# A change to a kernel

A Trainium2 kernel in raw Bass for eight cores. Each change is traced through the code before it is run; then its result is given, and at the end why.

## The inputs

From the reference program:

~~~python
kernel_name = 'mk_sandwich_d1_jaxref_1024_8fa582'
~~~

The reference program's inputs, by name, type and shape, before any split over the cores:

~~~text
L0_attn_x: float32 [8, 4096, 1024]
L0_ffn_slot_init: float32 [64, 1024]
L0_ffn_w1: float32 [2048, 512]
L0_ffn_b1: float32 [512]
L0_ffn_w2: float32 [512, 64]
L0_ffn_b2: float32 [64]
L0_ffn_tau: float32 [1]
L0_ffn_Wih: float32 [3072, 1024]
L0_ffn_Whh: float32 [3072, 1024]
L0_ffn_bih: float32 [3072]
L0_ffn_bhh: float32 [3072]
L0_ffn_wq: float32 [1024, 256]
L0_ffn_bq: float32 [256]
L0_ffn_wk: float32 [1024, 256]
L0_ffn_bk: float32 [256]
L0_ffn_wv: float32 [1024, 1024]
L0_ffn_bv: float32 [1024]
L0_ffn_ln_g: float32 [1024]
L0_ffn_ln_b: float32 [1024]
L0_ffn_wvp: float32 [1024, 1024]
L0_ffn_bvp: float32 [1024]
L0_ffn_wo: float32 [1024, 1024]
L0_ffn_bo: float32 [1024]
~~~

## The kernel

This version passes the check below.

~~~python
import numpy as np
import ml_dtypes
import concourse.bass as bass
import concourse.mybir as mybir
from concourse.bass_utils import run_bass_kernel_spmd
from contextlib import ExitStack
F32 = mybir.dt.float32
BF16 = mybir.dt.bfloat16
AF = mybir.ActivationFunctionType
OP = mybir.AluOpType
AX = mybir.AxisListType.X
P = 128
NT = 32
NP = NT // 2
D = 1024
H = 512
NS = 64
DQ = 256
EPS = 1e-5
ROOT_EPS = EPS ** 0.5
NCORES = 8
NX1 = 5
NPAIRED = 12
NX3 = 8
GC = 4
NW = 3
NSP = 4
NMID = 3
NCHUNK = 52
NG = NCHUNK // GC
ROWS = ("bhr", "bhz", "bhn", "bir", "biz", "bin", "bv", "bvp", "g", "b", "bo")
NROW = 2 * len(ROWS)
SELECT = {"r": ("bhr", "bir"), "z": ("bhz", "biz"), "hn": ("bhn",), "in": ("bin",), "bv": ("bv",),
          "bvp": ("bvp",), "g": ("g",), "b": ("b",), "bo0": 0, "bo1": 1}
NSEL = len(SELECT)
def _build():
    nc = bass.Bass("TRN2", target_bir_lowering=False, dynamic_dma_scratch_size=4096)
    def din(name, shp, dt=F32):
        return nc.dram_tensor(name, shp, dt, kind="ExternalInput").ap()
    x_d = din("x", [NT * P, D])
    out_d = nc.dram_tensor("out", [NT * P, D], F32, kind="ExternalOutput").ap()
    w1a_d = din("w1a", [GC, P, D])
    w1b_d = din("w1b", [GC, P, D])
    w2_d = din("w2", [P, 4 * NS])
    b1_d = din("b1", [H])
    b2_d = din("b2", [NS])
    tau_d = din("tau", [1])
    st_d = din("slotT", [P, 8 * NS])
    spk_d = din("slotP", [P, H])
    whh_d = din("whh", [3, 2, GC, P, D])
    wmid_d = din("wmid", [NG, GC, P, D])
    x2_d = nc.dram_tensor("x2", [2 * NSP * P, D], F32, kind="Internal").ap()
    rows_d = din("rows", [NROW, H])
    bqk_d = din("bqk", [P, 4])
    cmat_d = din("c_mat", [P, 4 * P], BF16)
    ce2_d = din("c_e2", [P, NT])
    cps_d = din("c_ps", [P, P])
    csel_d = din("c_sel", [NS, NSEL * P], BF16)
    x_r = x_d.rearrange("(j p) c -> p j c", p=P)
    out_r = out_d.rearrange("(j p) c -> p j c", p=P)
    x2_r = x2_d.rearrange("(j p) c -> p j c", p=P)
    def row(ap, n, parts):
        return ap.rearrange("(o j) -> o j", o=1).broadcast_to((parts, n))
    es = ExitStack()
    with es:
        sbt = lambda name, shp, dt=F32: es.enter_context(nc.sbuf_tensor(name, shp, dt))
        sem = lambda name: es.enter_context(nc.semaphore(name))
        sb_x = sbt("sb_x", [P, NT * D])
        cmat = sbt("cmat", [P, 4 * P], BF16)
        c_e2 = sbt("ce2", [P, NT])
        alpha = sbt("alpha", [P, NT * NS], BF16)
        gh = sbt("gh", [P, 3 * H])
        sT = sbt("sT", [P, 8 * NS], BF16)
        w2 = sbt("w2_s", [P, 4 * NS], BF16)
        b2b = sbt("b2b", [P, NS])
        mv = sbt("mv", [P, NT * 2])
        nm = sbt("nm", [P, NT])
        r1 = sbt("r1", [P, NT])
        sq = sbt("sqs", [P, NT])
        s2 = sq
        vr = sbt("vr", [P, NT])
        r3 = vr
        half = sbt("half", [P, 4])
        nb = sbt("nb", [P, NT])
        tmp = sbt("tmp", [P, 8])
        smT = sbt("smT", [P, 8], BF16)
        smf = sbt("smf", [P, 8])
        crow = sbt("crow", [P, H], BF16)
        brow = sbt("brow", [NS, H], BF16)
        csel = sbt("csel", [NS, NSEL * P], BF16)
        tau = sbt("tau_s", [P, 1])
        itau = sbt("itau", [P, 1])
        dnr = mv[:, 0:1]
        bn6 = sbt("bn6", [P, 24])
        bqk = sbt("bqk_s", [P, 4])
        wsl = sbt("wsl", [P, NW * GC * D], BF16)
        x1b = sbt("x1b", [P, NX1 * D], BF16)
        tri, upr, one, eye = (cmat[:, k * P:(k + 1) * P] for k in range(4))
        R0 = es.enter_context(nc.psum_tensor("R0", [P, D], F32))
        R1 = es.enter_context(nc.psum_tensor("R1", [P, D], F32))
        R2 = es.enter_context(nc.psum_tensor("R2", [P, D], F32))
        R3 = es.enter_context(nc.psum_tensor("R3", [P, D], F32))
        RR = [R0, R1, R2, R3]
        SI = R2[:, 0:H]
        XB = R2[:, H:D].bitcast(BF16)
        BA = R3[:, 0:H]
        BB = R3[:, H:D]
        SPARE = R0[:, H:D]
        DN = R1[:, 0:1]
        ea = ExitStack()
        sba = lambda name, shp, dt=F32: ea.enter_context(nc.sbuf_tensor(name, shp, dt))
        w1a = sba("w1a_s", [P, 8 * H], BF16)
        junk = sba("junk", [P, 2 * D], BF16)
        xT = sba("xT", [P, 2 * 8 * 2 * P], BF16)
        htb = sba("htb", [P, 4 * 2 * P], BF16)
        x3b = sba("x3b_s", [P, NX3 * D], BF16)
        db = sba("db", [P, 4 * NS])
        eb = db
        m8 = sba("m8", [P, 16])
        zb = sba("zb", [P, 4])
        rz = sba("rz", [P, 4])
        ea.close()
        w1b = x3b[:, 4 * D:4 * D + 8 * H]
        rowf = x3b[0:NS, 3 * D:4 * D].bitcast(F32)
        b1r = xT[0:NS, 8 * 2 * P:12 * 2 * P].bitcast(F32)
        xtail = sb_x[:, 24 * D:32 * D].bitcast(BF16)
        whh_at = (xtail[:, 0:8 * D], xtail[:, 8 * D:16 * D], wsl[:])
        em = ExitStack()
        sbm = lambda name, shp, dt=F32: em.enter_context(nc.sbuf_tensor(name, shp, dt))
        msl = sbm("msl", [P, NMID * GC * D], BF16)
        spk = x1b[:, 4 * D:5 * D].bitcast(F32)
        c_ps = sbm("cps", [P, P])
        aT = sbm("aT", [P, NP * P], BF16)
        siT = sbm("siT", [P, H], BF16)
        svd = sbm("svd", [P, D], BF16)
        snb = svd[:, 0:H]
        snT = svd[:, H:D]
        vb = siT
        svT = x1b[:, 4 * D:5 * D]
        svf = wsl[:, 8 * D:10 * D].bitcast(F32)
        qd = sbm("qd", [P, 2 * P], BF16)
        kTs = sbm("kTs", [P, 2 * NS], BF16)
        ebd = sbm("ebd", [P, P], BF16)
        ebT = sbm("ebT", [P, P], BF16)
        sm = sbm("smx", [P, 16])
        st3 = sbm("st3", [P, 4])
        em.close()
        pr = gh[:, 0:H]
        pz = gh[:, H:D]
        hn = gh[:, D:D + H]
        yv = pr
        def xs(j):
            return sb_x[:, j * D:(j + 1) * D]
        def x1s(j):
            return x1b[:, (j % NX1) * D:(j % NX1 + 1) * D]
        def x3s(j):
            return x3b[:, (j % NX3) * D:(j % NX3 + 1) * D]
        def pair(p):
            return sb_x[:, 2 * p * D:2 * (p + 1) * D]
        def slot(g):
            if NW <= g < NW + NSP:
                return pair(g - NW).bitcast(BF16)
            ten, k = ((wsl, g) if g < NW else (x1b, 0) if g == 7 else (msl, g - 8) if g < 11 else (wsl, g - 11))
            return ten[:, k * GC * D:(k + 1) * GC * D]
        def wch(c):
            return slot(c // GC)[:, (c % GC) * D:(c % GC + 1) * D]
        xTv = xT[:].rearrange("p (u c t k) -> p u c t k", u=2, t=2, k=P)
        s_xin = {a: sem(f"xin{a}") for a in (0, 1, *range(2, NT, 2))}
        s_wm = [sem(f"wm{g}") for g in range(NG)]
        s_whh = [[sem(f"whh{g}{u}") for u in range(2)] for g in range(3)]
        s_spill = [sem(f"spill{p}") for p in range(NSP)]
        s_back = [sem(f"back{p}") for p in range(NSP)]
        s_rows = [sem(f"rows{k}") for k in range(2)]
        (s_st, s_w1a, s_w1b, s_w2, s_cmat, s_e2, s_tau, s_b1, s_b2, s_sel, s_bqk, s_spk, s_ps, s_out) = (
            sem(f"d_{n}") for n in ("st", "w1a", "w1b", "w2", "cmat", "e2", "tau", "b1", "b2", "sel", "bqk",
                                    "spk", "ps", "out"))
        s_set, s_r1, s_s2, s_r3, s_x3 = (sem(n) for n in ("set", "r1", "s2", "r3", "x3"))
        s_x1 = [sem("x1even"), sem("x1odd")]
        s_bn, s_agg, s_var, s_x2, s_xT = (sem(n) for n in ("bn", "agg", "var", "x2", "xT"))
        s_log, s_top, s_low, s_dist, s_wgt, s_al = (sem(n) for n in ("log", "top", "low", "dist", "wgt", "al"))
        s_smT, s_bhi, s_brow, s_itau, s_csum, s_crow = (
            sem(n) for n in ("smT", "bhi", "brow", "itau", "csum", "crow"))
        s_cum, s_tr, s_hA, s_hB, s_lg, s_si, s_gate, s_c0 = (
            sem(n) for n in ("cum", "tr", "hA", "hB", "lg", "si", "gate", "c0"))
        s_sqc, s_sqx, s_gA, s_gB, s_exp, s_gh = (
            sem(n) for n in ("sqc", "sqx", "gA", "gB", "exp", "gh"))
        (s_dn, s_siT0, s_pr, s_pz, s_pn, s_alT, s_snT0, s_qk, s_sc, s_pv, s_ebT0, s_sco, s_gb, s_psm, s_yT0, s_pvp, s_svT0,
         s_po) = (sem("m_" + n) for n in ("dn", "siT0", "pr", "pz", "pn", "alT", "snT0", "qk", "sc", "pv", "ebT0", "sco",
                                          "gb", "psm", "yT0", "pvp", "svT0", "po"))
        (s_siT, s_ebd0, s_gates, s_snT, s_qk1, s_soft, s_norm, s_yT, s_svT, s_mean, s_svd0) = (
            sem("m_" + n) for n in ("siT", "ebd0", "gates", "snT", "qk1", "soft", "norm", "yT", "svT", "mean", "svd0"))
        (s_tr_r, s_tr_z, s_tr_n, s_aT, s_eb, s_vb, s_svb, s_svT1, s_svf, s_svd1, s_yrs) = (
            sem("m_" + n) for n in ("tanh_r", "tanh_z", "tanh_n", "aT", "eb", "vb", "svb", "svT1", "svf", "svd1",
                                    "yrs"))
        s_tp, s_tq, s_tv, s_ts, s_tf = (sem("t_" + n) for n in ("prod", "sqr", "var", "scale", "sum"))
        def group(j):
            return j // 2 if j < NPAIRED else NPAIRED // 2 + (j - NPAIRED) // 4
        def group_size(j):
            return (2 if j % 2 else 0) if j < NPAIRED else (4 if j % 4 == 3 else 0)
        def xin(j):
            return s_xin[j if j < 2 else j - j % 2]
        FIRST, LAST = -4, NP + 6
        SPILL_AT = {4: 0, 5: 1, 6: 2, 7: 3}
        LOAD_AT = {8: (2,), 10: (0, 1), 11: (3,), 12: (4,), 13: (5,), 14: (6,)}
        GATE_AT = {5: 0, 7: 1, 9: 2}
        turns = list(range(2 * NSP, NT)) + list(range(2 * NSP))
        def by4(ap):
            return ap.rearrange("p (t s) -> p t s", s=NS)
        def sp_program(s):
            def load_x(a, n):
                s.dma_start(out=sb_x[:, a * D:(a + n) * D].rearrange("p (j c) -> p j c", c=D),
                            in_=x_r[:, a:a + n, :]).then_inc(s_xin[a], 16)
            load_x(0, 1)
            load_x(1, 1)
            load_x(2, 2)
            load_x(4, 2)
            load_x(6, 2)
            s.wait_ge(s_w1a, 16)
            load_x(8, 2)
            s.wait_ge(s_w1b, 16)
            for a in range(10, 24, 2):
                load_x(a, 2)
            for i in range(FIRST, LAST):
                if i == NP:
                    s.dma_start(out=bqk[:], in_=bqk_d).then_inc(s_bqk, 16)
                    s.wait_ge(s_cum, NT)
                    s.dma_start(out=spk, in_=spk_d).then_inc(s_spk, 16)
                if i in SPILL_AT:
                    p = SPILL_AT[i]
                    s.wait_ge(s_x2, 2 * p + 2)
                    s.dma_start(out=x2_r[:, 2 * p:2 * p + 2, :],
                                in_=pair(p).rearrange("p (j c) -> p j c", c=D)).then_inc(s_spill[p], 16)
                if i in GATE_AT and GATE_AT[i] < 2:
                    g = GATE_AT[i]
                    s.wait_ge(s_gate, g + 1)
                    load_x(24 + 4 * g, 2)
                    load_x(26 + 4 * g, 2)
            s.wait_ge(s_al, NP // 2)
            s.wait_ge(s_si, NT)
            s.wait_ge(s_sqx, NT)
            s.dma_start(out=c_ps[:], in_=cps_d).then_inc(s_ps, 16)
            for p in range(NSP):
                s.wait_ge(s_spill[p], 16)
                if p == 0:
                    s.wait_ge(s_pz, 2)
                elif p < 3:
                    s.wait_ge(s_pn, p)
                else:
                    s.wait_ge(s_qk, 1)
                s.wait_ge(s_wm[12], 16)
                s.dma_start(out=pair(p).rearrange("p (j c) -> p j c", c=D),
                            in_=x2_r[:, 2 * p:2 * p + 2, :]).then_inc(s_back[p], 16)
            for u, j in enumerate(turns):
                s.wait_ge(s_tf, u + 1)
                s.dma_start(out=out_r[:, j, :], in_=xs(j)).then_inc(s_out, 16)
            s.wait_ge(s_out, 16 * NT)
        def pool_program(g):
            def load(name_sem, out, in_):
                g.dma_start(out=out, in_=in_).then_inc(name_sem, 16)
            def load_group(name_sem, out, in_):
                load(name_sem, out.rearrange("p (k c) -> p k c", c=D), in_.rearrange("k p c -> p k c"))
            def load_whh(n):
                for u in range(2):
                    load_group(s_whh[n][u], whh_at[n][:, u * GC * D:(u + 1) * GC * D], whh_d[n, u])
            def stats_pow(j):
                n = group_size(j)
                if n:
                    a = j - n + 1
                    g.wait_ge(s_var, group(j) + 1)
                    g.tensor_tensor(r1[:, a:j + 1], r1[:, a:j + 1], half[:, 0:n], op=OP.pow).then_inc(s_r1, 1)
            def make_x1(j):
                if not 0 <= j < NT:
                    return
                if j % (2 if j < NPAIRED else 4) == 0:
                    g.wait_ge(s_r1, group(j) + 1)
                if j >= NX1:
                    g.wait_ge(s_cum, j - NX1 + 3)
                g.tensor_scalar(x1s(j), xs(j), nm[:, j:j + 1], r1[:, j:j + 1],
                                op0=OP.add, op1=OP.mult).then_inc(s_x1[j % 2], 1)
            def scale2(j):
                if not 0 <= j < NT:
                    return
                g.wait_ge(s_sqc, j + 1)
                g.tensor_tensor(s2[:, j:j + 1], s2[:, j:j + 1], half[:, 0:1], op=OP.pow).then_inc(s_s2, 1)
            def make_x3(j):
                if not 0 <= j < NT:
                    return
                g.wait_ge(s_sqx, j + 1)
                g.tensor_tensor(r3[:, j:j + 1], r3[:, j:j + 1], half[:, 0:1], op=OP.pow).then_inc(s_r3, 1)
                g.wait_ge(s_r3, j + 1)
                if j == 3:
                    g.wait_ge(s_brow, 2)
                if j == 4:
                    g.wait_ge(s_c0, 1)
                if j >= NX3:
                    g.wait_ge(s_si, j - NX3 + 1)
                g.tensor_scalar(x3s(j), xs(j), nm[:, j:j + 1], r3[:, j:j + 1],
                                op0=OP.add, op1=OP.mult).then_inc(s_x3, 1)
            load(s_st, sT[:], st_d)
            g.memset(rowf, 0.0).then_inc(s_set, 1)
            g.memset(half[:], -0.5).then_inc(s_set, 1)
            g.memset(crow[:], 0.0).then_inc(s_set, 1)
            g.memset(brow[:], 0.0).then_inc(s_set, 1)
            g.wait_ge(s_xin[1], 16)
            load_group(s_w1a, w1a[:], w1a_d)
            load_group(s_w1b, w1b, w1b_d)
            load(s_w2, w2[:], w2_d)
            load_whh(0)
            g.wait_ge(s_set, 4)
            for i in range(FIRST, LAST):
                if i == 0:
                    load_whh(1)
                if i == 2:
                    load_whh(2)
                for n in LOAD_AT.get(i, ()):
                    p = n - NW
                    if p >= 0:
                        g.wait_ge(s_spill[p], 16)
                        g.wait_ge(s_sqx, 2 * p + 2)
                        g.wait_ge(s_x3, 2 * p + 2)
                    elif n < 2:
                        g.wait_ge(s_gate, 3)
                    load_group(s_wm[n], slot(n), wmid_d[n])
                if i == NP:
                    g.wait_ge(s_cum, NT)
                    load_group(s_wm[7], slot(7), wmid_d[7])
                make_x1(2 * i + 1)
                scale2(2 * i)
                if 2 * i + 4 >= NPAIRED and 2 * i + 7 < NT and i > 4:
                    stats_pow(2 * i + 6)
                make_x3(2 * i - 2)
                make_x3(2 * i - 1)
                scale2(2 * i + 1)
                if i > 4 and 2 * i + 7 < NT:
                    stats_pow(2 * i + 7)
                if i <= 4 and 2 * i + 4 >= 0:
                    stats_pow(2 * i + 5 if i < 4 else 2 * i + 7)
                make_x1(2 * i + 4)
            g.wait_ge(s_hA, NP)
            load_group(s_wm[8], slot(8), wmid_d[8])
            g.wait_ge(s_lg, NP)
            load_group(s_wm[9], slot(9), wmid_d[9])
            g.wait_ge(s_si, NT)
            load_group(s_wm[10], slot(10), wmid_d[10])
            for n in (11, 12):
                g.wait_ge(s_pr, n - 10)
                load_group(s_wm[n], slot(n), wmid_d[n])
            g.wait_ge(s_norm, 8)
            g.tensor_tensor(sm[:, 10:11], sm[:, 9:10], half[:, 0:1], op=OP.pow).then_inc(s_yrs, 1)
            for u, j in enumerate(turns):
                g.wait_ge(s_tq, u + 1)
                g.tensor_scalar(s2[:, j:j + 1], sq[:, j:j + 1], EPS, 1.0, op0=OP.add, op1=OP.mult).then_inc(s_tv, 1)
                g.wait_ge(s_tv, u + 1)
                g.tensor_tensor(s2[:, j:j + 1], s2[:, j:j + 1], half[:, 0:1], op=OP.pow).then_inc(s_ts, 1)
        def dve_program(v):
            def stats(j):
                b = bn6[:, (j % 2) * 12:(j % 2) * 12 + 12]
                v.wait_ge(xin(j), 16)
                v.bn_stats(b[:, 0:6], sb_x[:, j * D:j * D + H])
                v.bn_stats(b[:, 6:12], sb_x[:, j * D + H:(j + 1) * D]).then_inc(s_bn, 1)
                v.wait_ge(s_bn, j + 1)
                v.bn_aggr(mv[:, 2 * j:2 * j + 2], b).then_inc(s_agg, 1)
                n = group_size(j)
                if n:
                    a = j - n + 1
                    mvp = mv[:, 2 * a:2 * j + 2].rearrange("p (t k) -> p t k", k=2)
                    v.wait_ge(s_agg, j + 1)
                    v.tensor_scalar(nm[:, a:j + 1], mvp[:, :, 0], -1.0, None, op0=OP.mult)
                    v.tensor_scalar(nb[:, a:j + 1], mvp[:, :, 0], -1.0 / 32.0, ROOT_EPS / 32.0,
                                    op0=OP.mult, op1=OP.add)
                    v.tensor_scalar(r1[:, a:j + 1], mvp[:, :, 1], EPS, None, op0=OP.add).then_inc(s_var, 1)
            def make_x2(j):
                if not 0 <= j < NT:
                    return
                v.wait_ge(s_s2, j + 1)
                v.scalar_tensor_tensor(xs(j), RR[j % 2][:], s2[:, j:j + 1], xs(j),
                                       op0=OP.mult, op1=OP.add).then_inc(s_x2, 1)
            def evac_t(j):
                if not 0 <= j < NT:
                    return
                v.wait_ge(s_tr, j + 1)
                v.tensor_copy(xTv[:, j // 2 % 2, :, j % 2, :],
                              XB.rearrange("p (c k) -> p c k", k=P)).then_inc(s_xT, 1)
            def top(i):
                if not 0 <= i < NP:
                    return
                lg = BA[:, 0:2 * NS]
                o = (i % 2) * 2 * NS
                v.wait_ge(s_lg, i + 1)
                if i == 0:
                    v.wait_ge(s_b2, 16)
                v.tensor_tensor(by4(lg), by4(lg), b2b[:].unsqueeze(1).broadcast_to((P, 2, NS)),
                                op=OP.add).then_inc(s_log, 1)
                v.wait_ge(s_log, i + 1)
                for t2 in range(2):
                    v.max(out=m8[:, 8 * t2:8 * t2 + 8], in_=lg[:, t2 * NS:(t2 + 1) * NS]).then_inc(s_top, 1)
                for t2 in range(2):
                    v.wait_ge(s_top, 2 * i + t2 + 1)
                    v.tensor_scalar(db[:, o + t2 * NS:o + (t2 + 1) * NS], lg[:, t2 * NS:(t2 + 1) * NS],
                                    m8[:, 8 * t2 + 7:8 * t2 + 8], -1e30, op0=OP.is_lt, op1=OP.mult).then_inc(s_low, 1)
                for t2 in range(2):
                    v.wait_ge(s_low, 2 * i + t2 + 1)
                    v.scalar_tensor_tensor(db[:, o + t2 * NS:o + (t2 + 1) * NS], lg[:, t2 * NS:(t2 + 1) * NS],
                                           m8[:, 8 * t2:8 * t2 + 1], db[:, o + t2 * NS:o + (t2 + 1) * NS],
                                           op0=OP.subtract, op1=OP.add).then_inc(s_dist, 1)
            def weigh(i):
                if not (0 <= i < NP and i % 2):
                    return
                k = i // 2
                v.wait_ge(s_exp, k + 1)
                v.tensor_reduce(zb[:], by4(eb[:]), axis=AX, op=OP.add).then_inc(s_wgt, 1)
                v.wait_ge(s_wgt, 2 * k + 1)
                v.reciprocal(rz[:], zb[:]).then_inc(s_wgt, 1)
                v.wait_ge(s_wgt, 2 * k + 2)
                v.tensor_tensor(by4(alpha[:, 4 * k * NS:4 * (k + 1) * NS]), by4(eb[:]),
                                rz[:].unsqueeze(2).broadcast_to((P, 4, NS)), op=OP.mult).then_inc(s_al, 1)
            def slot_mean():
                v.wait_ge(s_st, 16)
                v.tensor_reduce(smf[:], by4(sT[:]), axis=AX, op=OP.add).then_inc(s_smT, 1)
                v.wait_ge(s_smT, 1)
                v.tensor_scalar(smT[:], smf[:], 1.0 / NS, None, op0=OP.mult).then_inc(s_smT, 1)
            def bias_rows():
                v.wait_ge(s_set, 4)
                v.wait_ge(s_rows[0], 16)
                v.wait_ge(s_rows[1], 16)
                v.tensor_copy(brow[0:32, :], rowf[0:32, :]).then_inc(s_brow, 1)
                v.tensor_copy(htb[32:64, H:D], rowf[32:64, :]).then_inc(s_bhi, 1)
                v.wait_ge(s_bhi, 1)
                v.tensor_tensor(brow[32:64, :], rowf[32:64, :], htb[32:64, H:D],
                                op=OP.subtract).then_inc(s_brow, 1)
            def tau_row():
                v.wait_ge(s_tau, 16)
                v.tensor_reduce(tmp[:, 0:1], tau[:], axis=AX, op=OP.max,
                                apply_absolute_value=True).then_inc(s_itau, 1)
                v.wait_ge(s_itau, 1)
                v.tensor_scalar(tmp[:, 1:2], tmp[:, 0:1], 0.1, None, op0=OP.add).then_inc(s_itau, 1)
                v.wait_ge(s_itau, 2)
                v.reciprocal(itau[:], tmp[:, 1:2]).then_inc(s_itau, 1)
            def const_row():
                v.wait_ge(s_c0, 1)
                v.wait_ge(s_b1, 16)
                v.tensor_tensor(b1r, SI[0:NS, :], b1r, op=OP.add).then_inc(s_csum, 1)
                v.wait_ge(s_csum, 1)
                v.tensor_copy(crow[0:1, :], b1r[0:1, :]).then_inc(s_crow, 1)
                v.tensor_copy(htb[32:33, 0:H], b1r[32:33, :]).then_inc(s_csum, 1)
                v.wait_ge(s_csum, 2)
                v.tensor_tensor(crow[32:33, :], b1r[32:33, :], htb[32:33, 0:H],
                                op=OP.subtract).then_inc(s_crow, 1)
            for i in range(FIRST, LAST):
                if i == 0:
                    slot_mean()
                    bias_rows()
                    tau_row()
                if i == 2:
                    const_row()
                weigh(i - 4)
                if i == 4:
                    stats(12)
                if i > 4 and 2 * i + 6 < NT:
                    stats(2 * i + 6)
                evac_t(2 * i - 3)
                make_x2(2 * i)
                top(i - 3)
                if i == 4:
                    stats(13)
                if i > 4 and 2 * i + 7 < NT:
                    stats(2 * i + 7)
                if -2 <= i < 4:
                    stats(2 * i + 4)
                    stats(2 * i + 5)
                if i == 4:
                    stats(14)
                    stats(15)
                evac_t(2 * i - 2)
                make_x2(2 * i + 1)
            v.wait_ge(s_dn, 2)
            v.tensor_scalar(dnr, DN, 1e-8, None, op0=OP.add).then_inc(s_siT, 1)
            v.wait_ge(s_siT, 1)
            v.reciprocal(dnr, dnr).then_inc(s_siT, 1)
            v.wait_ge(s_siT, 2)
            v.wait_ge(s_si, NT)
            v.wait_ge(s_sqx, NT)
            v.tensor_scalar(snb, SI, dnr, None, op0=OP.mult).then_inc(s_siT, 1)
            def turned(dst, dup=1):
                xv = XB[:, 0:4 * P].rearrange("p (k h s) -> p k h s", h=2, s=NS)
                return dst.rearrange("p (h k u s) -> p k h u s", h=2, k=4, u=dup)[:, :, :, 0, :], xv
            v.memset(ebd[:], 0.0).then_inc(s_ebd0, 1)
            v.wait_ge(s_siT0, 1)
            v.tensor_copy(*turned(siT[:])).then_inc(s_siT, 1)
            v.wait_ge(s_pr, 2)
            v.wait_ge(s_gh, 3)
            v.tensor_tensor(pr, BA, pr, op=OP.add).then_inc(s_gates, 1)
            v.wait_ge(s_tr_r, 1)
            v.scalar_tensor_tensor(hn, pr, 1.0, hn, op0=OP.add, op1=OP.mult).then_inc(s_gates, 1)
            v.wait_ge(s_pz, 2)
            v.tensor_tensor(pz, BB, pz, op=OP.add).then_inc(s_gates, 1)
            v.wait_ge(s_pn, 2)
            v.wait_ge(s_gates, 2)
            v.scalar_tensor_tensor(hn, hn, 0.5, R0[:, 0:H], op0=OP.mult, op1=OP.add).then_inc(s_gates, 1)
            v.wait_ge(s_tr_z, 1)
            v.tensor_scalar(pr, pz, -0.5, 0.5, op0=OP.mult, op1=OP.add).then_inc(s_gates, 1)
            v.wait_ge(s_spk, 16)
            v.scalar_tensor_tensor(spk, pz, 1.0, spk, op0=OP.add, op1=OP.mult).then_inc(s_gates, 1)
            v.wait_ge(s_tr_n, 1)
            v.wait_ge(s_gates, 5)
            v.tensor_tensor(hn, hn, pr, op=OP.mult).then_inc(s_gates, 1)
            v.wait_ge(s_gates, 7)
            v.scalar_tensor_tensor(snb, spk, 0.5, hn, op0=OP.mult, op1=OP.add).then_inc(s_gates, 1)
            v.wait_ge(s_gates, 8)
            v.scalar_tensor_tensor(hn, spk, 0.5, hn, op0=OP.mult, op1=OP.add).then_inc(s_gates, 1)
            v.wait_ge(s_snT0, 1)
            v.tensor_copy(*turned(snT)).then_inc(s_snT, 1)
            v.wait_ge(s_qk, 1)
            v.wait_ge(s_bqk, 16)
            for k in range(2):
                v.tensor_scalar(qd[:, k * P:(k + 1) * P].rearrange("p (u s) -> p u s", s=NS),
                                R0[:, k * NS:(k + 1) * NS].unsqueeze(1).broadcast_to((P, 2, NS)), bqk[:, k:k + 1],
                                1.0 / 16.0, op0=OP.add, op1=OP.mult).then_inc(s_qk1, 1)
                v.tensor_scalar(kTs[:, k * NS:(k + 1) * NS], R0[:, (2 + k) * NS:(3 + k) * NS], bqk[:, 2 + k:3 + k],
                                None, op0=OP.add).then_inc(s_qk1, 1)
            v.wait_ge(s_sc, 1)
            v.tensor_reduce(sm[:, 0:1], R1[:, H:H + NS], axis=AX, op=OP.max).then_inc(s_soft, 1)
            v.wait_ge(s_soft, 1)
            v.tensor_scalar(sm[:, 1:2], sm[:, 0:1], -1.0, None, op0=OP.mult).then_inc(s_soft, 1)
            v.wait_ge(s_eb, 2)
            v.reciprocal(sm[:, 3:4], sm[:, 2:3]).then_inc(s_soft, 1)
            v.wait_ge(s_ebT0, 1)
            v.tensor_copy(ebT[:], XB[:, 0:P]).then_inc(s_soft, 1)
            v.wait_ge(s_sco, 1)
            v.wait_ge(s_soft, 3)
            v.wait_ge(s_gates, 9)
            v.scalar_tensor_tensor(yv, BB, sm[:, 3:4], hn, op0=OP.mult, op1=OP.add).then_inc(s_norm, 1)
            v.wait_ge(s_norm, 1)
            v.bn_stats(bn6[:, 0:6], yv).then_inc(s_norm, 1)
            v.wait_ge(s_norm, 2)
            v.bn_aggr(st3[:, 0:2], bn6[:, 0:6]).then_inc(s_norm, 1)
            v.wait_ge(s_norm, 3)
            v.tensor_tensor(st3[:, 2:3], st3[:, 0:1], st3[:, 0:1], op=OP.mult).then_inc(s_norm, 1)
            v.wait_ge(s_psm, 1)
            v.tensor_copy(sm[:, 4:7], R1[:, H:H + 3]).then_inc(s_norm, 1)
            v.wait_ge(s_norm, 5)
            v.tensor_scalar(sm[:, 7:8], sm[:, 4:5], -1.0, None, op0=OP.mult).then_inc(s_norm, 1)
            v.wait_ge(s_norm, 6)
            v.scalar_tensor_tensor(sm[:, 8:9], sm[:, 4:5], sm[:, 7:8], sm[:, 6:7],
                                   op0=OP.mult, op1=OP.add).then_inc(s_norm, 1)
            v.wait_ge(s_norm, 7)
            v.scalar_tensor_tensor(sm[:, 9:10], sm[:, 5:6], EPS, sm[:, 8:9],
                                   op0=OP.add, op1=OP.add).then_inc(s_norm, 1)
            v.wait_ge(s_gb, 2)
            v.scalar_tensor_tensor(yv, yv, sm[:, 7:8], SI, op0=OP.add, op1=OP.mult).then_inc(s_norm, 1)
            v.wait_ge(s_norm, 9)
            v.wait_ge(s_yrs, 1)
            v.scalar_tensor_tensor(snb, yv, sm[:, 10:11], R1[:, 0:H], op0=OP.mult, op1=OP.add).then_inc(s_norm, 1)
            v.wait_ge(s_yT0, 1)
            v.tensor_copy(*turned(siT[:])).then_inc(s_yT, 1)
            v.wait_ge(s_svT0, 1)
            v.tensor_copy(*turned(svT, 2)).then_inc(s_svT, 1)
            v.wait_ge(s_svf, 2)
            v.tensor_scalar(sm[:, 13:14], sm[:, 11:12], sm[:, 12:13], -1.0 / D,
                            op0=OP.add, op1=OP.mult).then_inc(s_mean, 1)
            v.wait_ge(s_mean, 1)
            v.tensor_scalar(svd[:, 0:H], svf[:, 0:H], sm[:, 13:14], None, op0=OP.add).then_inc(s_svd0, 1)
            for u, j in enumerate(turns):
                v.wait_ge(s_ts, u + 1)
                if j < 2 * NSP and j % 2 == 0:
                    v.wait_ge(s_back[j // 2], 16)
                v.scalar_tensor_tensor(xs(j), RR[u % 4][:], s2[:, j:j + 1], xs(j),
                                       op0=OP.mult, op1=OP.add).then_inc(s_tf, 1)
        def act_program(a):
            def load(name_sem, out, in_):
                a.dma_start(out=out, in_=in_).then_inc(name_sem, 16)
            def sq_c(j):
                if not 0 <= j < NT:
                    return
                if j == 0:
                    a.wait_ge(s_e2, 16)
                else:
                    a.wait_ge(s_sqc, j)
                a.wait_ge(s_cum, j + 1)
                a.activation(junk[:, 0:D], RR[j % 2][:], AF.Square, scale=1.0 / 32.0, bias=c_e2[:, j:j + 1],
                             accum_out=sq[:, j:j + 1]).then_inc(s_sqc, 1)
            def sq_x(j):
                if not 0 <= j < NT:
                    return
                a.wait_ge(s_x2, j + 1)
                if j:
                    a.wait_ge(s_sqx, j)
                a.activation(junk[:, D:2 * D], xs(j), AF.Square, scale=1.0 / 32.0, bias=nb[:, j:j + 1],
                             accum_out=vr[:, j:j + 1]).then_inc(s_sqx, 1)
            def gelu_a(i):
                if 0 <= i < NP:
                    a.wait_ge(s_hA, i + 1)
                    a.activation(htb[:, 0:H], BA, AF.Gelu).then_inc(s_gA, 1)
            def gelu_b(i):
                if 0 <= i < NP:
                    a.wait_ge(s_hB, i + 1)
                    a.activation(htb[:, H:D], BB, AF.Gelu).then_inc(s_gB, 1)
            def exps(i):
                if not (0 <= i < NP and i % 2):
                    return
                k = i // 2
                a.preload_act_table(AF.Exp)
                if k == 0:
                    a.wait_ge(s_itau, 3)
                a.wait_ge(s_dist, 4 * k + 4)
                a.activation(eb[:], db[:], AF.Exp, scale=itau[:]).then_inc(s_exp, 1)
                if k < NT // 4 - 1:
                    a.preload_act_table(AF.Gelu)
            load(s_cmat, cmat[:], cmat_d)
            load(s_e2, c_e2[:], ce2_d)
            a.wait_ge(s_set, 1)
            for k, o in enumerate((0, 32)):
                load(s_rows[k], rowf[o:o + NROW, :], rows_d)
            a.wait_ge(s_xin[0], 16)
            load(s_tau, tau[:], row(tau_d, 1, P))
            load(s_b1, b1r, row(b1_d, H, NS))
            load(s_b2, b2b[:], row(b2_d, NS, P))
            a.wait_ge(s_xin[2], 16)
            load(s_sel, csel[:], csel_d)
            a.preload_act_table(AF.Gelu)
            for i in range(FIRST, LAST):
                sq_c(2 * i)
                gelu_b(i - 3)
                if i in GATE_AT:
                    n = GATE_AT[i]
                    a.wait_ge(s_gate, n + 1)
                    a.activation(gh[:, n * H:(n + 1) * H], BB, AF.Identity).then_inc(s_gh, 1)
                gelu_a(i - 3)
                sq_x(2 * i - 1)
                sq_c(2 * i + 1)
                sq_x(2 * i)
                exps(i - 3)
            a.wait_ge(s_al, NP // 2)
            a.preload_act_table(AF.Exp)
            a.wait_ge(s_gates, 1)
            a.activation(pr, pr, AF.Tanh, scale=0.5).then_inc(s_tr_r, 1)
            a.wait_ge(s_gates, 3)
            a.activation(pz, pz, AF.Tanh, scale=0.5).then_inc(s_tr_z, 1)
            a.wait_ge(s_gates, 4)
            a.activation(hn, hn, AF.Tanh).then_inc(s_tr_n, 1)
            def keep_alpha_t(q):
                a.wait_ge(s_alT, q + 1)
                a.activation(aT[:, 4 * q * P:4 * (q + 1) * P], SPARE.bitcast(BF16)[:, 0:4 * P],
                             AF.Identity).then_inc(s_aT, 1)
            keep_alpha_t(0)
            keep_alpha_t(1)
            keep_alpha_t(2)
            a.wait_ge(s_soft, 2)
            for h in range(2):
                a.activation(ebd[h * NS:(h + 1) * NS, h * NS:(h + 1) * NS], R1[h * NS:(h + 1) * NS, H:H + NS], AF.Exp,
                             bias=sm[h * NS:(h + 1) * NS, 1:2],
                             accum_out=sm[h * NS:(h + 1) * NS, 2:3]).then_inc(s_eb, 1)
            keep_alpha_t(3)
            a.wait_ge(s_pv, 2)
            a.activation(vb[:], BA, AF.Identity).then_inc(s_vb, 1)
            a.wait_ge(s_pvp, 2)
            a.activation(vb[:], BA, AF.Identity).then_inc(s_svb, 1)
            a.wait_ge(s_svT, 1)
            a.activation(svT.rearrange("p (h k u s) -> p k h u s", h=2, k=4, u=2)[:, :, :, 1, :],
                         XB[:, 0:4 * P].rearrange("p (k h s) -> p k h s", h=2, s=NS), AF.Identity).then_inc(s_svT1, 1)
            for h in range(2):
                a.wait_ge(s_po, h + 1)
                a.activation(svf[:, h * H:(h + 1) * H], R0[:, h * H:(h + 1) * H], AF.Identity,
                             accum_out=sm[:, 11 + h:12 + h]).then_inc(s_svf, 1)
            a.wait_ge(s_mean, 1)
            a.activation(svd[:, H:D], svf[:, H:D], AF.Identity, bias=sm[:, 13:14]).then_inc(s_svd1, 1)
            for u, j in enumerate(turns):
                a.wait_ge(s_tp, u + 1)
                if u:
                    a.wait_ge(s_tq, u)
                a.activation(svT, RR[u % 4][:], AF.Square, scale=1.0 / 32.0,
                             accum_out=sq[:, j:j + 1]).then_inc(s_tq, 1)
        def pe_program(e):
            def cumsum(j):
                if not 0 <= j < NT:
                    return
                R = RR[j % 2]
                if j >= 2:
                    e.wait_ge(s_x2, j - 1)
                    for h in range(2):
                        e.matmul(R[:, h * H:(h + 1) * H], upr, x1s(j - 2)[:, h * H:(h + 1) * H],
                                 start=False, stop=False, skip_group_check=True)
                if j >= 1:
                    for h in range(2):
                        e.matmul(R[:, h * H:(h + 1) * H], one, x1s(j - 1)[:, h * H:(h + 1) * H],
                                 start=(j == 1), stop=False, skip_group_check=True)
                else:
                    e.wait_ge(s_cmat, 16)
                e.wait_ge(s_x1[j % 2], j // 2 + 1)
                e.matmul(R[:, 0:H], tri, x1s(j)[:, 0:H], start=(j == 0), stop=True, skip_group_check=True)
                e.matmul(R[:, H:D], tri, x1s(j)[:, H:D], start=(j == 0), stop=True,
                         skip_group_check=True).then_inc(s_cum, 1)
            def trans(j):
                if not 0 <= j < NT:
                    return
                e.wait_ge(s_x3, j + 1)
                if j % 2:
                    e.wait_ge(s_xT, j)
                for dc in range(8):
                    t = e.transpose(XB[:, dc * P:(dc + 1) * P], x3s(j)[:, dc * P:(dc + 1) * P], eye)
                t.then_inc(s_tr, 1)
            def hidden(i, bank, jcs):
                for q, jc in enumerate(jcs):
                    ob = bank[:, q * 2 * P:(q + 1) * 2 * P]
                    for dc in range(8):
                        e.matmul(ob, w1a[:, dc * H + jc * P:dc * H + (jc + 1) * P],
                                 xT[:, (8 * (i % 2) + dc) * 2 * P:(8 * (i % 2) + dc + 1) * 2 * P],
                                 start=(q == 0 and dc == 0), stop=False, skip_group_check=True)
                    if i == 0 and q == 0:
                        e.wait_ge(s_crow, 2)
                    t = e.matmul(ob, crow[:, jc * P:(jc + 1) * P], one.unsqueeze(1).broadcast_to((P, 2, P)),
                                 start=False, stop=True, skip_group_check=True)
                return t
            def hidden_a(i):
                if not 0 <= i < NP:
                    return
                if i >= 1:
                    e.wait_ge(s_dist, 2 * i)
                hidden(i, BA, (0, 1)).then_inc(s_hA, 1)
            def hidden_b(i):
                if not 0 <= i < NP:
                    return
                e.wait_ge(s_xT, 2 * i + 2)
                if i == 0:
                    e.wait_ge(s_w1a, 16)
                if i + 2 in GATE_AT:
                    e.wait_ge(s_gh, GATE_AT[i + 2] + 1)
                hidden(i, BB, (2, 3)).then_inc(s_hB, 1)
            def logits(i):
                if not 0 <= i < NP:
                    return
                e.wait_ge(s_gA, i + 1)
                if i == 0:
                    e.wait_ge(s_w2, 16)
                for t2 in range(2):
                    for jc in range(4):
                        t = e.matmul(BA[:, t2 * NS:(t2 + 1) * NS],
                                     htb[:, jc * 2 * P + t2 * P:jc * 2 * P + (t2 + 1) * P],
                                     w2[:, jc * NS:(jc + 1) * NS], start=(t2 == 0 and jc == 0), stop=(jc == 3),
                                     skip_group_check=True)
                t.then_inc(s_lg, 1)
            def slot_in(j):
                if not 0 <= j < NT:
                    return
                if j % 4 == 0:
                    e.wait_ge(s_al, j // 4 + 1)
                for h in range(2):
                    t = e.matmul(SI[h * NS:(h + 1) * NS, :], alpha[:, j * NS:(j + 1) * NS],
                                 x3s(j)[:, h * H:(h + 1) * H], start=(j == 0), stop=(j == NT - 1),
                                 skip_group_check=True)
                t.then_inc(s_si, 1)
            def add_rows(out, what, first=True):
                k = list(SELECT).index(what)
                return e.matmul(out, csel[:, k * P:(k + 1) * P], brow[:], start=first, stop=False,
                                skip_group_check=True)
            def gate_h(g):
                e.wait_ge(s_gB, g * 2 + 3)
                if g == 0:
                    e.wait_ge(s_sel, 16)
                    e.wait_ge(s_brow, 2)
                add_rows(BB, ("r", "z", "hn")[g])
                for dc in range(8):
                    if dc % GC == 0:
                        e.wait_ge(s_whh[g][dc // GC], 16)
                    for h in range(2):
                        t = e.matmul(BB[h * NS:(h + 1) * NS, :], sT[:, dc * NS:(dc + 1) * NS],
                                     whh_at[g][:, dc * D + h * H:dc * D + (h + 1) * H], start=False, stop=(dc == 7),
                                     skip_group_check=True)
                t.then_inc(s_gate, 1)
            def const_sum():
                e.wait_ge(s_w1b, 16)
                e.wait_ge(s_smT, 2)
                for dc in range(8):
                    t = e.matmul(SI[0:NS, :], smT[:, dc:dc + 1].broadcast_to((P, NS)), w1b[:, dc * H:(dc + 1) * H],
                                 start=(dc == 0), stop=(dc == 7))
                t.then_inc(s_c0, 1)
            def busy(n, bank):
                for _ in range(n):
                    e.matmul(bank, one, cmat[:], start=True, stop=True, skip_group_check=True)
            def weight_sum(tiles):
                for j in tiles:
                    for h in range(2):
                        t = e.matmul(DN[h * NS:(h + 1) * NS, :], alpha[:, j * NS:(j + 1) * NS], one[:, 0:1],
                                     start=(j == 0), stop=(j == NT - 1), skip_group_check=True)
                t.then_inc(s_dn, 1)
            for i in range(FIRST, LAST):
                if i == 2:
                    const_sum()
                if i == NP + 2:
                    e.wait_ge(s_x2, NT)
                    e.wait_ge(s_al, 7)
                    weight_sum(range(0, NT - 4))
                if i == NP + 3:
                    busy(16, SPARE)
                trans(2 * i - 3)
                if i in GATE_AT:
                    gate_h(GATE_AT[i])
                if i == NP + 3:
                    e.wait_ge(s_al, 8)
                    weight_sum(range(NT - 4, NT))
                cumsum(2 * i + 1)
                logits(i - 3)
                slot_in(2 * i - 10)
                slot_in(2 * i - 9)
                hidden_b(i - 2)
                trans(2 * i - 2)
                cumsum(2 * i + 2)
                hidden_a(i - 2)
            busy(8, SPARE)
            def proj(bank, lhs, c0, done, first=False):
                for dc in range(8):
                    if dc % GC == 0:
                        e.wait_ge(s_wm[(c0 + dc) // GC], 16)
                    for h in range(2):
                        t = e.matmul(bank[h * NS:(h + 1) * NS, :], lhs[:, dc * NS:(dc + 1) * NS],
                                     wch(c0 + dc)[:, h * H:(h + 1) * H], start=(first and dc == 0),
                                     stop=(dc == 7), skip_group_check=True)
                    if dc % GC == GC - 1:
                        t.then_inc(done, 1)
            def alpha_t(q):
                if q:
                    e.wait_ge(s_aT, q)
                for k in range(4):
                    t = e.transpose(SPARE.bitcast(BF16)[:, k * P:(k + 1) * P],
                                    alpha[:, (4 * q + k) * P:(4 * q + k + 1) * P], eye)
                t.then_inc(s_alT, 1)
            def turn(src, done):
                for k in range(4):
                    t = e.transpose(XB[:, k * P:(k + 1) * P], src[:, k * P:(k + 1) * P], eye)
                t.then_inc(done, 1)
            e.wait_ge(s_siT, 3)
            turn(snb, s_siT0)
            e.wait_ge(s_siT, 4)
            proj(BA, siT, 0, s_pr, True)
            proj(BB, siT, 8, s_pz, True)
            add_rows(R0[:, 0:H], "in")
            proj(R0[:, 0:H], siT, 16, s_pn)
            alpha_t(0)
            e.wait_ge(s_gates, 3)
            busy(2, BB)
            alpha_t(1)
            busy(2, BB)
            e.wait_ge(s_gates, 8)
            turn(snb, s_snT0)
            e.wait_ge(s_snT, 1)
            e.wait_ge(s_wm[6], 16)
            for m in range(4):
                for dc in range(8):
                    o = (dc % 2) * H + m * P
                    t = e.matmul(R0[:, m * NS:(m + 1) * NS], wch(24 + dc // 2)[:, o:o + P],
                                 snT[:, dc * NS:(dc + 1) * NS], start=(m == 0 and dc == 0), stop=(dc == 7),
                                 skip_group_check=True)
            t.then_inc(s_qk, 1)
            alpha_t(2)
            busy(3, BB)
            e.wait_ge(s_qk1, 4)
            e.matmul(R1[:, H:H + NS], qd[:, 0:P], kTs[:, 0:NS], start=True, stop=False)
            e.matmul(R1[:, H:H + NS], qd[:, P:2 * P], kTs[:, NS:2 * NS], start=False, stop=True).then_inc(s_sc, 1)
            add_rows(BA, "bv")
            proj(BA, snT, 28, s_pv)
            e.wait_ge(s_eb, 2)
            e.wait_ge(s_ebd0, 1)
            e.transpose(XB[:, 0:P], ebd[:], eye).then_inc(s_ebT0, 1)
            alpha_t(3)
            busy(2, BB)
            e.wait_ge(s_soft, 4)
            e.wait_ge(s_vb, 1)
            e.matmul(BB, ebT[:], vb[:], start=True, stop=True).then_inc(s_sco, 1)
            add_rows(SI, "g").then_inc(s_gb, 1)
            add_rows(R1[:, 0:H], "b").then_inc(s_gb, 1)
            e.wait_ge(s_aT, 4)
            busy(4, SPARE)
            e.wait_ge(s_norm, 4)
            e.wait_ge(s_ps, 16)
            e.matmul(R1[:, H:H + 3], c_ps[:], st3[:, 0:3], start=True, stop=True).then_inc(s_psm, 1)
            busy(14, SPARE)
            e.wait_ge(s_norm, 10)
            turn(snb, s_yT0)
            busy(3, SPARE)
            add_rows(BA, "bvp")
            e.wait_ge(s_yT, 1)
            proj(BA, siT, 36, s_pvp)
            busy(3, SPARE)
            e.wait_ge(s_svb, 1)
            turn(vb, s_svT0)
            busy(4, SPARE)
            for h in range(2):
                add_rows(R0[:, h * H:(h + 1) * H], f"bo{h}")
            e.wait_ge(s_svT, 1)
            e.wait_ge(s_svT1, 1)
            for h in range(2):
                for dc in range(8):
                    if dc % GC == 0:
                        e.wait_ge(s_wm[(44 + dc) // GC], 16)
                    t = e.matmul(R0[:, h * H:(h + 1) * H], svT[:, dc * P:(dc + 1) * P],
                                 wch(44 + dc)[:, h * H:(h + 1) * H], start=False, stop=(dc == 7),
                                 skip_group_check=True)
                t.then_inc(s_po, 1)
            e.wait_ge(s_svd0, 1)
            e.wait_ge(s_svd1, 1)
            for u, j in enumerate(turns):
                R = RR[u % 4]
                r = (j % 2) * NS
                if u >= 4:
                    e.wait_ge(s_tf, u - 3)
                for h in range(2):
                    t = e.matmul(R[:, h * H:(h + 1) * H], aT[r:r + NS, (j // 2) * P:(j // 2 + 1) * P],
                                 svd[r:r + NS, h * H:(h + 1) * H], start=True, stop=True)
                t.then_inc(s_tp, 1)
        blk = es.enter_context(nc.Block())
        @blk.sync
        def _(s):
            sp_program(s)
        @blk.gpsimd
        def _(g):
            pool_program(g)
        @blk.vector
        def _(v):
            dve_program(v)
        @blk.scalar
        def _(a):
            act_program(a)
        @blk.tensor
        def _(e):
            pe_program(e)
    return nc
def _consts():
    tri = np.triu(np.ones((P, P)))
    cm = np.concatenate([tri, np.ones((P, P)) - tri, np.ones((P, P)), np.eye(P)], axis=1)
    t = np.arange(NT * P, dtype=np.float64).reshape(NT, P).T
    e2 = (EPS ** 0.5 * (t + 1.0) / 32.0).astype(np.float32)
    k = np.arange(P) % NS
    ps = (0.5 * (k[:, None] == k[None, :])).astype(np.float32)
    sel = np.zeros((NS, NSEL, P))
    for k, what in enumerate(SELECT.values()):
        for base in (0, 32):
            if isinstance(what, int):
                sel[base + 2 * ROWS.index("bo") + what, k, :] = 1.0
                continue
            for name in what:
                for h in range(2):
                    sel[base + 2 * ROWS.index(name) + h, k, h * NS:(h + 1) * NS] = 1.0
    sel = sel.reshape(NS, NSEL * P).astype(ml_dtypes.bfloat16)
    return cm.astype(ml_dtypes.bfloat16), np.ascontiguousarray(e2), ps, sel
def _chunks(w):
    return np.ascontiguousarray(w.reshape(8, P, w.shape[1]))
def kernel(**inputs):
    nc = _build()
    f = {k.replace("L0_ffn_", ""): np.ascontiguousarray(np.asarray(v, dtype=np.float32))
         for k, v in inputs.items()}
    x = f["L0_attn_x"]
    cm, e2, ps, sel = _consts()
    pm = lambda w: np.ascontiguousarray(w.reshape(-1, P, w.shape[1]).transpose(1, 0, 2).reshape(P, -1))
    two = lambda w: np.ascontiguousarray(w.reshape(GC, 2, P, H).transpose(0, 2, 1, 3)).reshape(GC, P, D)
    wihT = f["Wih"].T
    whhT = f["Whh"].T
    wqk = np.concatenate([f["wq"], f["wk"]], axis=1)
    wmid = np.concatenate(
        [_chunks(np.ascontiguousarray(wihT[:, g * D:(g + 1) * D])) for g in range(3)]
        + [wqk.reshape(4, 2, P, H).transpose(0, 2, 1, 3).reshape(4, P, D)]
        + [_chunks(f[k]) for k in ("wv", "wvp", "wo")], axis=0)
    shared = {
        "w1a": two(f["w1"][:D]), "w1b": two(f["w1"][D:]), "w2": pm(f["w2"]),
        "b1": f["b1"], "b2": f["b2"], "tau": f["tau"],
        "slotT": pm(np.ascontiguousarray(f["slot_init"].T)),
        "slotP": np.concatenate([f["slot_init"][:, :H], f["slot_init"][:, H:]], axis=0),
        "whh": np.stack([_chunks(whhT[:, g * D:(g + 1) * D]) for g in range(3)]).reshape(3, 2, GC, P, D),
        "wmid": np.ascontiguousarray(wmid).reshape(NG, GC, P, D),
        "rows": np.concatenate([f["bhh"], f["bih"]] + [f[k] for k in ("bv", "bvp", "ln_g", "ln_b", "bo")])
        .reshape(NROW, H),
        "bqk": np.ascontiguousarray(np.concatenate([f["bq"].reshape(2, P), f["bk"].reshape(2, P)]).T),
        "c_mat": cm, "c_e2": e2, "c_ps": ps, "c_sel": sel,
    }
    in_maps = [dict(shared, x=np.ascontiguousarray(x[c])) for c in range(NCORES)]
    res = run_bass_kernel_spmd(nc, in_maps, core_ids=list(range(NCORES)))
    return np.stack([r["out"] for r in res.results], axis=0)
~~~

## The check

Each version is built for the chip and then run in the instruction-level simulator with its race detector on. The run must end, and the outputs must be finite and agree with the reference within bounds. A version can fail by a data race, a semaphore race, a deadlock, NaN or inf, wrong values, a read of memory that it has not written, or a refusal by the build. The simulator fills memory that was never written with NaN and refuses most reads of bytes that still belong to an earlier tile.

## Change 1, to the kernel above

~~~diff
--- before.py
+++ after.py
@@ -621,13 +621,13 @@
             for i in range(FIRST, LAST):
                 sq_c(2 * i)
                 gelu_b(i - 3)
+                gelu_a(i - 3)
+                sq_x(2 * i - 1)
+                sq_c(2 * i + 1)
                 if i in GATE_AT:
                     n = GATE_AT[i]
                     a.wait_ge(s_gate, n + 1)
                     a.activation(gh[:, n * H:(n + 1) * H], BB, AF.Identity).then_inc(s_gh, 1)
-                gelu_a(i - 3)
-                sq_x(2 * i - 1)
-                sq_c(2 * i + 1)
                 sq_x(2 * i)
                 exps(i - 3)
             a.wait_ge(s_al, NP // 2)
@@ -793,18 +793,21 @@
                 if i == NP + 3:
                     busy(16, SPARE)
                 trans(2 * i - 3)
-                if i in GATE_AT:
-                    gate_h(GATE_AT[i])
                 if i == NP + 3:
                     e.wait_ge(s_al, 8)
                     weight_sum(range(NT - 4, NT))
                 cumsum(2 * i + 1)
                 logits(i - 3)
+                if i in GATE_AT:
+                    gate_h(GATE_AT[i])
                 slot_in(2 * i - 10)
                 slot_in(2 * i - 9)
-                hidden_b(i - 2)
+                if i not in GATE_AT:
+                    hidden_b(i - 2)
                 trans(2 * i - 2)
                 cumsum(2 * i + 2)
+                if i in GATE_AT:
+                    hidden_b(i - 2)
                 hidden_a(i - 2)
             busy(8, SPARE)
             def proj(bank, lhs, c0, done, first=False):
~~~

### Trace

1. Hunks in order.
 - ACT loop: `gelu_a(i - 3)`, `sq_x(2 * i - 1)` and `sq_c(2 * i + 1)` now precede the gate copy BB -> `gh`, which waits on `s_gate` and posts `s_gh`.
 - PE loop, removal: `gate_h` leaves its place after `trans(2 * i - 3)`.
 - PE loop, insertion: `gate_h` follows `logits(i - 3)`. It touches BB, `s_gB`, `s_whh` and `s_gate`.
 - PE loop, `hidden_b(i - 2)`: for i in {5, 7, 9} it follows `trans(2 * i - 2)` and `cumsum(2 * i + 2)`. It touches BB, `xT`, `s_xT`, `s_gh` and `s_hB`. `trans` touches XB, the second bank of R2.

2. Does the ACT reorder close a cycle? At i=5 ACT runs sq_c(10), gelu_b(2), gelu_a(2), sq_x(9), sq_c(11), gate copy 0, sq_x(10).
 - gelu_a(2) needs `s_hA` 3, posted by PE at i=4.
 - sq_x(9) needs `s_x2` 10, from make_x2(9) at DVE i=4.
 - sq_c(11) needs `s_cum` 12, from cumsum(11), which PE issues before gate_h(0).
 - The copy needs `s_gate` 1, and gate_h(0) needs `s_gB` 3 from gelu_b(2), earlier on ACT.
 - logits(2), now ahead of gate_h(0), needs `s_gA` 3, also posted before the copy.
 No cycle appears here. The same offsets hold at i=7 (`s_gB` 5) and i=9 (`s_gB` 7).

3. Is BB safe? hidden_b(2) wrote it at PE i=4; gelu_b(2) read it; gate_h(0) waits `s_gB` 3. hidden_b(3) then waits `if i + 2 in GATE_AT: e.wait_ge(s_gh, GATE_AT[i + 2] + 1)`, so `s_gh` 1, after the copy. Writer and reader alternate under semaphores, which closes BB.

4. Can PE stall with hidden_b(3) late? cumsum(12) needs `s_x2` 11, from make_x2(10).
 - DVE reaches it after weigh(1), stats(16) and evac_t(7).
 - evac_t(7) needs `s_tr` 8, posted by trans(7) at the head of the iteration.
 - make_x2(10) needs `s_s2` 11, from scale2(10), fed by sq_c(10).
 - trans(8) needs `s_x3` 9; make_x3(8) needs `s_sqx` 9 and `s_si` 1, the latter from slot_in(0), still ahead of trans(8).
 Progress is possible, so no deadlock.

5. Moving hidden_b also moves its wait, `e.wait_ge(s_xT, 2 * i + 2)`. For hidden_b(3) that is `s_xT` 8, meaning evac_t(7) has read XB. Who needed it? `trans` holds `if j % 2: e.wait_ge(s_xT, j)`, so an odd tile waits for its predecessor's evacuation, while an even tile has no wait of its own. In the passing order trans(8) came after hidden_b(3), and that `s_xT` 8 protected XB. Now trans(8) comes first.

6. Does another wait between trans(7) and trans(8) imply evac_t(7)? DVE at i=5 runs weigh(1), stats(16), evac_t(7), make_x2(10).
 - cumsum(11) waits `s_x2` 10 (make_x2(9), DVE i=4) and `s_x1[1]` 6: both predate evac_t(7).
 - logits(2) waits `s_gA` 3: ACT, fed by `s_hA` 3.
 - gate_h(0) waits `s_gB` 3, `s_sel`, `s_brow` and `s_whh`: none involves evac_t(7).
 - slot_in(0) waits `s_al` 1, posted by weigh(1), just before evac_t(7) in the queue.
 - trans(8) waits `s_x3` 9. Its Pool chain is `s_cum` 9, `s_sqc` 11, `s_sqx` 9, `s_r3` 9, `s_si` 1; stats_pow(16) does nothing because group_size(16) is 0. sq_x(8) leads to make_x2(8), at DVE i=4.
 None reaches evac_t(7).

7. So trans(8) writes `XB[:, dc * P:(dc + 1) * P]` for all 1024 bf16 columns while `v.tensor_copy(xTv[...], XB...)` of tile 7 may still be pending or reading. Both use the same bank and partitions. The Trainium skill's PSUM page says a TensorE write and a VectorE read on one bank and quadrant need a semaphore guard and otherwise collide. The later `s_x2` 11 in cumsum(12) would imply evac_t(7), but it stands after trans(8).

8. Middle and last trips: i=7 has trans(12) against evac_t(11), with `s_al` 2 from weigh(3), again before evac_t(11). i=9 has trans(16) against evac_t(15). At i=6 and i=8 hidden_b stays ahead of trans and `s_xT` guards it.

9. The first fault met is the unordered pair on XB at i=5: PE write of tile 8 against DVE read of tile 7. Wrong transposed values would be a consequence on unlucky schedules; the missing order exists on every schedule. A data race is forecast.

Verdict before the run: it fails with a data race (chance of passing: 4 in 100).

### Result

The version failed with a data race.

~~~text
PsumBankConflict: PSUM bank conflict (core 0): PE WRITE(R2) and the earlier DVE READ(R2) both use PSUM bank 5, partitions 0-31, and nothing orders them: the earlier instruction is DVE instruction #119 and engine PE is only synchronized with DVE instructions through #115.
Prior Instruction I-862 : DVE TensorCopy out=[dt.bfloat16@xT_set+2176:[[4096, 128], [256, 8], [1, 128]]] in=[dt.bfloat16@R2_set+1024:[[2048, 128], [1, 1024]]]  update:S[xT]++1
Current Instruction I-2199 :  PE Matmult out=[dt.bfloat16@R2_set+1024:[[2048, 128], [1, 128]]] in=[dt.bfloat16@cmat_set+384:[[512, 128], [1, 128]], dt.bfloat16@x3b_s_set:[[8192, 128], [1, 128]]] start_tensor_calc=True stop_tensor_calc=True is_transpose=True tile_size=(128, 128) tile_position=(0, 0) 
~~~

## Trying a fix

Steps 5 to 7 found it: the DVE read is `evac_t(7)` (#119, `xT_set+2176`), the PE write is `trans(8)` from `x3b_s_set` offset 0, and PE is synchronized only through #115. The wait belongs in `trans` for every tile after 0, covering i=7 and i=9 too.

~~~diff
--- before.py
+++ after.py
@@ -695,5 +695,5 @@
                     return
                 e.wait_ge(s_x3, j + 1)
-                if j % 2:
+                if j:
                     e.wait_ge(s_xT, j)
                 for dc in range(8):
~~~

Every transpose after tile 0 now waits until the previous tile has left XB. For even tiles this is the count that `hidden_b` waited for before `trans` in the passing order, and `evac_t(7)` needs only `trans(7)`, so no new cycle is expected. BB stays alternated by `s_gB`, `s_gate` and `s_gh`, and the xT halves are reused only after `hidden_a`. The remaining risk is a second fault from the delayed gate copy or `slot_in`, which looks small. Chance of passing: 95 in 100.

The patched version passed the check.

The run confirms that the moved order passes once even tiles wait; the patched version was not run on a chip. The patch cures the fault. It gives up no part of the change, only the chance that `trans` of an even tile overlaps the previous evacuation, which the passing kernel excluded too. "`evac_t(7)` needs only `trans(7)`" holds for its own wait; on DVE it also stands behind `weigh(1)` and `stats(16)`. By the code, `e.wait_ge(s_xT, 2 * i - 2)` placed just ahead of `trans(2 * i - 2)` in the trips of `GATE_AT` would order the same pairs; that form was not run.

## Why change 1 failed

The rule, from the Trainium skill's PSUM page and the message: a TensorE write and a VectorE read on one PSUM bank and quadrant must be ordered, by one semaphore or by a chain of them. Before the change, the wait inside `hidden_b`, which stood ahead of the even tile's `trans` on PE, protected XB.

A chip is exposed too: by the same page, overlapping accesses raise `PSUM_COLLISION` and can return wrong data; how often they would overlap here was not measured.

The trace in hindsight. The forecast was right, and steps 5 and 6 decided it. The message fits the DVE order in step 6: #115 is the last instruction of `weigh(1)`, which posts `s_al` 1, #116 to #118 are the three instructions of `stats(16)`, and #119 is `evac_t(7)`. The finding of steps 2 and 4 that there is no deadlock is borne out for the moved order by the patched version, which keeps that order and adds an `s_xT` wait for every even tile after tile 0. Step 8's later pairs are covered by the same wait.

To carry over. When a change moves a block of TensorE work past another, list each wait inside the moved block and check whether the instructions it now follows, such as a transpose into a shared PSUM bank, relied on that wait for their own buffer.
